# Full recommendation tower in raw Bass: index gather, DRAM restaging, two interaction layers with symmetric pair folding, and the top MLP

A Trainium2 kernel in raw Bass, reviewed for correctness before it was run.

## The reference

~~~python
import numpy as np
import jax
import jax.numpy as jnp
def _softmax(x, axis=-1):
    return jax.nn.softmax(x, axis=axis)
def _gelu(x):
    return jax.nn.gelu(x, approximate=True)
def _silu(x):
    return jax.nn.silu(x)
def _sigmoid(x):
    return jax.nn.sigmoid(x)
def _layernorm(x, axis=-1, eps=1e-05):
    m = jnp.mean(x, axis=axis, keepdims=True)
    v = jnp.var(x, axis=axis, keepdims=True)
    return (x - m) / jnp.sqrt(v + eps)
def _scatter_add(tgt, idx, src, axis=0):
    return tgt.at[idx].add(src)
def _segment_sum(src, seg, n):
    return jax.ops.segment_sum(src, seg, n)
kernel_name = 'mk_dlrm_tower_d1_rec_r8_a5d795'
def setup_inputs(seed: int=0):
    np.random.seed(seed)
    _w = jnp.asarray
    def _rec_inputs():
        import jax
        import jax.numpy as jnp
        _tk = jax.random.key(seed)
        dense_ctx = jax.random.normal(jax.random.fold_in(_tk, 190), (1024, 16), jnp.float32)
        ids = jnp.stack([jax.random.randint(jax.random.fold_in(_tk, 200 + f), (1024,), 0, v, jnp.int32) for f, v in enumerate([12500, 125000, 1250, 125000, 1000, 12500, 1000, 125000, 1000, 12500, 1250, 1250, 1250, 1000, 12500, 1000, 1000, 12500, 1000, 1250, 1000, 1250, 1250, 1250, 1000, 1000, 1000, 1250, 12500, 1000, 1250, 1250])], axis=1)
        tbl_0 = 0.05 * jax.random.normal(jax.random.fold_in(_tk, 500 + 0), (12500, 64), jnp.float32)
        tbl_1 = 0.05 * jax.random.normal(jax.random.fold_in(_tk, 500 + 1), (125000, 64), jnp.float32)
        tbl_2 = 0.05 * jax.random.normal(jax.random.fold_in(_tk, 500 + 2), (1250, 64), jnp.float32)
        tbl_3 = 0.05 * jax.random.normal(jax.random.fold_in(_tk, 500 + 3), (125000, 64), jnp.float32)
        tbl_4 = 0.05 * jax.random.normal(jax.random.fold_in(_tk, 500 + 4), (1000, 64), jnp.float32)
        tbl_5 = 0.05 * jax.random.normal(jax.random.fold_in(_tk, 500 + 5), (12500, 64), jnp.float32)
        tbl_6 = 0.05 * jax.random.normal(jax.random.fold_in(_tk, 500 + 6), (1000, 64), jnp.float32)
        tbl_7 = 0.05 * jax.random.normal(jax.random.fold_in(_tk, 500 + 7), (125000, 64), jnp.float32)
        tbl_8 = 0.05 * jax.random.normal(jax.random.fold_in(_tk, 500 + 8), (1000, 64), jnp.float32)
        tbl_9 = 0.05 * jax.random.normal(jax.random.fold_in(_tk, 500 + 9), (12500, 64), jnp.float32)
        tbl_10 = 0.05 * jax.random.normal(jax.random.fold_in(_tk, 500 + 10), (1250, 64), jnp.float32)
        tbl_11 = 0.05 * jax.random.normal(jax.random.fold_in(_tk, 500 + 11), (1250, 64), jnp.float32)
        tbl_12 = 0.05 * jax.random.normal(jax.random.fold_in(_tk, 500 + 12), (1250, 64), jnp.float32)
        tbl_13 = 0.05 * jax.random.normal(jax.random.fold_in(_tk, 500 + 13), (1000, 64), jnp.float32)
        tbl_14 = 0.05 * jax.random.normal(jax.random.fold_in(_tk, 500 + 14), (12500, 64), jnp.float32)
        tbl_15 = 0.05 * jax.random.normal(jax.random.fold_in(_tk, 500 + 15), (1000, 64), jnp.float32)
        tbl_16 = 0.05 * jax.random.normal(jax.random.fold_in(_tk, 500 + 16), (1000, 64), jnp.float32)
        tbl_17 = 0.05 * jax.random.normal(jax.random.fold_in(_tk, 500 + 17), (12500, 64), jnp.float32)
        tbl_18 = 0.05 * jax.random.normal(jax.random.fold_in(_tk, 500 + 18), (1000, 64), jnp.float32)
        tbl_19 = 0.05 * jax.random.normal(jax.random.fold_in(_tk, 500 + 19), (1250, 64), jnp.float32)
        tbl_20 = 0.05 * jax.random.normal(jax.random.fold_in(_tk, 500 + 20), (1000, 64), jnp.float32)
        tbl_21 = 0.05 * jax.random.normal(jax.random.fold_in(_tk, 500 + 21), (1250, 64), jnp.float32)
        tbl_22 = 0.05 * jax.random.normal(jax.random.fold_in(_tk, 500 + 22), (1250, 64), jnp.float32)
        tbl_23 = 0.05 * jax.random.normal(jax.random.fold_in(_tk, 500 + 23), (1250, 64), jnp.float32)
        tbl_24 = 0.05 * jax.random.normal(jax.random.fold_in(_tk, 500 + 24), (1000, 64), jnp.float32)
        tbl_25 = 0.05 * jax.random.normal(jax.random.fold_in(_tk, 500 + 25), (1000, 64), jnp.float32)
        tbl_26 = 0.05 * jax.random.normal(jax.random.fold_in(_tk, 500 + 26), (1000, 64), jnp.float32)
        tbl_27 = 0.05 * jax.random.normal(jax.random.fold_in(_tk, 500 + 27), (1250, 64), jnp.float32)
        tbl_28 = 0.05 * jax.random.normal(jax.random.fold_in(_tk, 500 + 28), (12500, 64), jnp.float32)
        tbl_29 = 0.05 * jax.random.normal(jax.random.fold_in(_tk, 500 + 29), (1000, 64), jnp.float32)
        tbl_30 = 0.05 * jax.random.normal(jax.random.fold_in(_tk, 500 + 30), (1250, 64), jnp.float32)
        tbl_31 = 0.05 * jax.random.normal(jax.random.fold_in(_tk, 500 + 31), (1250, 64), jnp.float32)
        _rk = jax.random.fold_in(_tk, 7)
        W_top1 = 0.0693375 * jax.random.normal(jax.random.fold_in(_tk, 801), (208, 512), jnp.float32)
        W_top2 = 0.0441942 * jax.random.normal(jax.random.fold_in(_tk, 802), (512, 256), jnp.float32)
        W_top3 = 0.0625 * jax.random.normal(jax.random.fold_in(_tk, 803), (256, 1), jnp.float32)
        b_top1 = jnp.zeros((512,), jnp.float32)
        b_top2 = jnp.zeros((256,), jnp.float32)
        return (dense_ctx, ids, tbl_0, tbl_1, tbl_2, tbl_3, tbl_4, tbl_5, tbl_6, tbl_7, tbl_8, tbl_9, tbl_10, tbl_11, tbl_12, tbl_13, tbl_14, tbl_15, tbl_16, tbl_17, tbl_18, tbl_19, tbl_20, tbl_21, tbl_22, tbl_23, tbl_24, tbl_25, tbl_26, tbl_27, tbl_28, tbl_29, tbl_30, tbl_31, W_top1, b_top1, W_top2, b_top2, W_top3)
    dense_ctx, ids, tbl_0, tbl_1, tbl_2, tbl_3, tbl_4, tbl_5, tbl_6, tbl_7, tbl_8, tbl_9, tbl_10, tbl_11, tbl_12, tbl_13, tbl_14, tbl_15, tbl_16, tbl_17, tbl_18, tbl_19, tbl_20, tbl_21, tbl_22, tbl_23, tbl_24, tbl_25, tbl_26, tbl_27, tbl_28, tbl_29, tbl_30, tbl_31, W_top1, b_top1, W_top2, b_top2, W_top3 = _rec_inputs()
    def _L0_rec_setup():
        import jax, jax.numpy as jnp
        import numpy as np
        B, F, D = (256, 32, 64)
        LAYER_SIZE = (128, 128)
        def _cin_layer(h, x0, W, b):
            bsz, H, d = h.shape
            M = x0.shape[1]
            z = jnp.einsum('bhd,bmd->bhmd', h, x0).reshape(bsz, H * M, d)
            out = jnp.einsum('bcd,oc->bod', z, W) + b[None, :, None]
            return jax.nn.relu(out)
        key = jax.random.key(seed)
        k1, k2, k3 = jax.random.split(key, 3)
        inputs = jax.random.normal(k1, (B, F, D), dtype=jnp.float32)
        W0 = jax.random.normal(k2, (LAYER_SIZE[0], F * F), dtype=jnp.float32) * 0.03
        b0 = jnp.zeros((LAYER_SIZE[0],), dtype=jnp.float32)
        W1 = jax.random.normal(k3, (LAYER_SIZE[1], LAYER_SIZE[0] // 2 * F), dtype=jnp.float32) * 0.03
        b1 = jnp.zeros((LAYER_SIZE[1],), dtype=jnp.float32)
        return {'inputs': inputs, 'W0': W0, 'b0': b0, 'W1': W1, 'b1': b1}
    _L0_rec_all = _L0_rec_setup()
    _L0_rec_in = {k: v for k, v in _L0_rec_all.items() if k in ('W0', 'b0', 'W1', 'b1')}
    del _L0_rec_all
    return {'dense_ctx': dense_ctx, 'ids': ids, 'tbl_0': tbl_0, 'tbl_1': tbl_1, 'tbl_2': tbl_2, 'tbl_3': tbl_3, 'tbl_4': tbl_4, 'tbl_5': tbl_5, 'tbl_6': tbl_6, 'tbl_7': tbl_7, 'tbl_8': tbl_8, 'tbl_9': tbl_9, 'tbl_10': tbl_10, 'tbl_11': tbl_11, 'tbl_12': tbl_12, 'tbl_13': tbl_13, 'tbl_14': tbl_14, 'tbl_15': tbl_15, 'tbl_16': tbl_16, 'tbl_17': tbl_17, 'tbl_18': tbl_18, 'tbl_19': tbl_19, 'tbl_20': tbl_20, 'tbl_21': tbl_21, 'tbl_22': tbl_22, 'tbl_23': tbl_23, 'tbl_24': tbl_24, 'tbl_25': tbl_25, 'tbl_26': tbl_26, 'tbl_27': tbl_27, 'tbl_28': tbl_28, 'tbl_29': tbl_29, 'tbl_30': tbl_30, 'tbl_31': tbl_31, 'W_top1': W_top1, 'b_top1': b_top1, 'W_top2': W_top2, 'b_top2': b_top2, 'W_top3': W_top3, 'L0_rec_W0': _L0_rec_in['W0'], 'L0_rec_b0': _L0_rec_in['b0'], 'L0_rec_W1': _L0_rec_in['W1'], 'L0_rec_b1': _L0_rec_in['b1']}
def reference(dense_ctx, ids, tbl_0, tbl_1, tbl_2, tbl_3, tbl_4, tbl_5, tbl_6, tbl_7, tbl_8, tbl_9, tbl_10, tbl_11, tbl_12, tbl_13, tbl_14, tbl_15, tbl_16, tbl_17, tbl_18, tbl_19, tbl_20, tbl_21, tbl_22, tbl_23, tbl_24, tbl_25, tbl_26, tbl_27, tbl_28, tbl_29, tbl_30, tbl_31, W_top1, b_top1, W_top2, b_top2, W_top3, L0_rec_W0, L0_rec_b0, L0_rec_W1, L0_rec_b1):
    import jax
    import jax.numpy as jnp
    def _L0_rec_ref(inputs, W0, b0, W1, b1):
        import jax, jax.numpy as jnp
        import numpy as np
        B, F, D = (256, 32, 64)
        LAYER_SIZE = (128, 128)
        def _cin_layer(h, x0, W, b):
            bsz, H, d = h.shape
            M = x0.shape[1]
            z = jnp.einsum('bhd,bmd->bhmd', h, x0).reshape(bsz, H * M, d)
            out = jnp.einsum('bcd,oc->bod', z, W) + b[None, :, None]
            return jax.nn.relu(out)
        out0 = _cin_layer(inputs, inputs, W0, b0)
        half = LAYER_SIZE[0] // 2
        next_hidden = out0[:, :half, :]
        direct0 = out0[:, half:, :]
        direct1 = _cin_layer(next_hidden, inputs, W1, b1)
        result = jnp.concatenate([direct0, direct1], axis=1)
        return jnp.sum(result, axis=-1)
    e = jnp.stack([tbl_0[ids[:, 0]], tbl_1[ids[:, 1]], tbl_2[ids[:, 2]], tbl_3[ids[:, 3]], tbl_4[ids[:, 4]], tbl_5[ids[:, 5]], tbl_6[ids[:, 6]], tbl_7[ids[:, 7]], tbl_8[ids[:, 8]], tbl_9[ids[:, 9]], tbl_10[ids[:, 10]], tbl_11[ids[:, 11]], tbl_12[ids[:, 12]], tbl_13[ids[:, 13]], tbl_14[ids[:, 14]], tbl_15[ids[:, 15]], tbl_16[ids[:, 16]], tbl_17[ids[:, 17]], tbl_18[ids[:, 18]], tbl_19[ids[:, 19]], tbl_20[ids[:, 20]], tbl_21[ids[:, 21]], tbl_22[ids[:, 22]], tbl_23[ids[:, 23]], tbl_24[ids[:, 24]], tbl_25[ids[:, 25]], tbl_26[ids[:, 26]], tbl_27[ids[:, 27]], tbl_28[ids[:, 28]], tbl_29[ids[:, 29]], tbl_30[ids[:, 30]], tbl_31[ids[:, 31]]], axis=1)
    z = _L0_rec_ref(e, L0_rec_W0, L0_rec_b0, L0_rec_W1, L0_rec_b1)
    z = z.reshape(z.shape[0], -1)
    h = jnp.concatenate([z, dense_ctx], axis=1)
    h = jnp.maximum(h @ W_top1 + b_top1, 0.0)
    h = jnp.maximum(h @ W_top2 + b_top2, 0.0)
    y = h @ W_top3
    return y
_drawn_inputs = setup_inputs
def setup_inputs(seed=0):
    import zlib
    import numpy as np
    out = dict(_drawn_inputs(seed))
    spreads = {'b_top1': (0.0, 2.0),
     'b_top2': (0.0, 2.0),
     'L0_rec_b0': (0.0, 0.1),
     'L0_rec_b1': (0.0, 0.605)}
    factors = {'tbl_0': 8.0,
     'tbl_1': 8.0,
     'tbl_2': 8.0,
     'tbl_3': 8.0,
     'tbl_4': 8.0,
     'tbl_5': 8.0,
     'tbl_6': 8.0,
     'tbl_7': 8.0,
     'tbl_8': 8.0,
     'tbl_9': 8.0,
     'tbl_10': 8.0,
     'tbl_11': 8.0,
     'tbl_12': 8.0,
     'tbl_13': 8.0,
     'tbl_14': 8.0,
     'tbl_15': 8.0,
     'tbl_16': 8.0,
     'tbl_17': 8.0,
     'tbl_18': 8.0,
     'tbl_19': 8.0,
     'tbl_20': 8.0,
     'tbl_21': 8.0,
     'tbl_22': 8.0,
     'tbl_23': 8.0,
     'tbl_24': 8.0,
     'tbl_25': 8.0,
     'tbl_26': 8.0,
     'tbl_27': 8.0,
     'tbl_28': 8.0,
     'tbl_29': 8.0,
     'tbl_30': 8.0,
     'tbl_31': 8.0,
     'L0_rec_W0': 8.0,
     'L0_rec_W1': 7.944,
     'dense_ctx': 21.377}
    for name, (base, spread) in spreads.items():
        noise = np.random.default_rng([zlib.crc32(name.encode()), seed]).standard_normal(out[name].shape)
        drawn = base * np.exp(spread * noise) if base else spread * noise
        out[name] = jnp.asarray(drawn.astype(out[name].dtype))
    for name, factor in factors.items():
        out[name] = (out[name] * factor).astype(out[name].dtype)
    return out
~~~

## The kernel

A first version; none has passed the check yet.

The kernel gathers 16 samples of 32 embeddings per tile and restages them in DRAM as `xs`, with the first 16 fields repeated. It reloads them as one repeated copy and four rotated copies, so that field pairs lie on 128 partitions. Layer 0 uses the symmetry of the products: it adds mirrored weights, halves the diagonal and treats the half-turn pairs apart. Layer 1 multiplies the hidden rows with the same rotated copies through a ring of five product buffers. Five hand-synchronised engine streams overlap tile k+1 of layer 0 with tile k of layer 1, and a three-layer MLP runs at the end.

~~~python
import concourse.bass as bass
from concourse import mybir
from contextlib import ExitStack
VOCABS = [12500, 125000, 1250, 125000, 1000, 12500, 1000, 125000, 1000, 12500, 1250, 1250, 1250, 1000, 12500, 1000,
          1000, 12500, 1000, 1250, 1000, 1250, 1250, 1250, 1000, 1000, 1000, 1250, 12500, 1000, 1250, 1250]
P = 128
B = 1024
F = 32
D = 64
O = 128
HID = 64
CTX = 16
T1 = 512
T2 = 256
BS = 16
N = BS * D
NB = B // BS
BANK = 512
HALVES = N // BANK
R = 4
NT = 4
NHT = 4
UNIT = 2
RING = 5
U0 = NT // UNIT
U1 = NHT * NT // UNIT
US = U0 + U1
HALFTURN = F // 2
def build_tower(nc, table, ids, field_row, half_scale, w0_direct, w0_mirror, w0h_direct, w0h_mirror, w1,
                b0, b1, dense, wtop1, btop1, wtop2, btop2, wtop3, out):
    fp32 = mybir.dt.float32
    i32 = mybir.dt.int32
    ALU = mybir.AluOpType
    ACT = mybir.ActivationFunctionType
    AX = mybir.AxisListType.X
    ctx = ExitStack()
    with ctx:
        def sb(name, shape, dt=fp32):
            return ctx.enter_context(nc.sbuf_tensor(name, shape, dt))
        def pb(name, shape):
            return ctx.enter_context(nc.psum_tensor(name, shape, fp32))
        def sem(name):
            return ctx.enter_context(nc.semaphore(name))
        xs = nc.dram_tensor("xs", [NB, F + HALFTURN, N], fp32).ap()
        ids_sb = sb("ids_sb", [P, NB * 4], i32)
        row_of_field = sb("row_of_field", [P, 1], i32)
        rows = sb("rows", [P, NB * 4], i32)
        idx_now = [sb(f"idx_now{g}", [P, 4], i32) for g in range(2)]
        gathered = [sb(f"gathered{g}", [P, 4 * D]) for g in range(2)]
        base = [sb(f"base{b}", [P, 1, N]) for b in range(2)]
        rot = [sb(f"rot{b}", [P, NT, N]) for b in range(2)]
        lo_half = [sb(f"lo_half{b}", [HALFTURN, N]) for b in range(2)]
        hi_half = [sb(f"hi_half{b}", [HALFTURN, N]) for b in range(2)]
        hid = [sb(f"hid{b}", [P, NHT, N]) for b in range(2)]
        prods = sb("prods", [P, RING * UNIT, N])
        prod = [prods[:, u * UNIT:(u + 1) * UNIT, :] for u in range(RING)]
        prod_half = sb("prod_half", [HALFTURN, N])
        act0 = [sb(f"act0_{b}", [P, N]) for b in range(2)]
        act1 = [sb(f"act1_{b}", [P, N]) for b in range(2)]
        w0_sb = sb("w0_sb", [P, NT, O])
        w0m_sb = sb("w0m_sb", [P, NT, O])
        w0h_sb = sb("w0h_sb", [HALFTURN, O])
        w0hm_sb = sb("w0hm_sb", [HALFTURN, O])
        half_sb = sb("half_sb", [P, 1])
        w1_sb = sb("w1_sb", [P, NHT * NT, O])
        b0_sb = sb("b0_sb", [O, 1])
        b1_sb = sb("b1_sb", [O, 1])
        pooled0 = sb("pooled0", [P, B])
        pooled1 = sb("pooled1", [P, B])
        wt1a = sb("wt1a", [P, T1])
        wt1b = sb("wt1b", [P, T1])
        bt1 = sb("bt1", [P, T1 // P])
        wt2 = sb("wt2", [P, T1 // P, T2])
        bt2 = sb("bt2", [P, T2 // P])
        wt3 = sb("wt3", [P, T2 // P])
        top1 = prods[:, 0:T1 // P, :]
        top2 = prods[:, T1 // P:(T1 + T2) // P, :]
        y_sb = prods[0:1, (T1 + T2) // P, :]
        out0 = pb("out0", [O, N])
        out1 = [pb(f"out1_{b}", [O, N]) for b in range(2)]
        acc3 = pb("acc3", [P, 2, BANK])
        tops = [acc3[:, 0, :], acc3[:, 1, :]]
        ids_in = sem("ids_in")
        rows_ready = sem("rows_ready")
        idx_ready = sem("idx_ready")
        gather_done = [sem(f"gather_done{g}") for g in range(2)]
        store_done = [sem(f"store_done{g}") for g in range(2)]
        w0_in = sem("w0_in")
        w1_in = sem("w1_in")
        wtop_in = sem("wtop_in")
        w0_summed = sem("w0_summed")
        w0_ready = sem("w0_ready")
        zeroed = sem("zeroed")
        x_loaded = [sem(f"x_loaded{b}") for b in range(2)]
        hid_loaded = [sem(f"hid_loaded{b}") for b in range(2)]
        prod_ready = sem("prod_ready")
        prod_used = sem("prod_used")
        half_ready = sem("half_ready")
        half_used = sem("half_used")
        act0_ready = sem("act0_ready")
        act1_ready = sem("act1_ready")
        pooled0_done = sem("pooled0_done")
        pooled1_done = sem("pooled1_done")
        top_ready = sem("top_ready")
        top_read = sem("top_read")
        y_ready = sem("y_ready")
        y_out = sem("y_out")
        X_DMAS = 1 + NT + 2
        HID_DMAS = 6
        block = ctx.enter_context(nc.Block())
        def wait(eng, s, value):
            if not isinstance(value, int) or value > 0:
                eng.wait_ge(s, value)
        @block.sync
        def _(sp):
            sp.dma_start(ids_sb[:, :], ids).then_inc(ids_in, 16)
            sp.dma_start(row_of_field[:, :], field_row).then_inc(ids_in, 16)
            for dst, src in ((w0_sb, w0_direct), (w0m_sb, w0_mirror)):
                sp.dma_start(dst[:, :, :], src).then_inc(w0_in, 16)
            for dst, src in ((w0h_sb, w0h_direct), (w0hm_sb, w0h_mirror), (half_sb, half_scale), (b0_sb, b0)):
                sp.dma_start(dst[:, :], src).then_inc(w0_in, 16)
            def store(k, g, nth):
                sp.wait_ge(gather_done[g], nth * 64)
                lower = xs[k, 0:F, :].rearrange("m (b c) -> (m b) c", c=4 * D)
                upper = xs[k, F:F + HALFTURN, :].rearrange("m (b c) -> (m b) c", c=4 * D)
                sp.dma_start(lower, gathered[g][:, :]).then_inc(store_done[g], 16)
                sp.dma_start(upper, gathered[g][0:HALFTURN * 4, :]).then_inc(store_done[g], 16)
            def load(k, b, nth):
                wait(sp, prod_ready, (k - 1) * US + U0)
                wait(sp, half_ready, k - 1)
                sp.wait_ge(store_done[b], nth * 32)
                tile = xs[k, 0:F, :]
                row = N
                for r in range(1):
                    src = bass.AP(tensor=tile.tensor, offset=tile.offset, ap=[[row, F], [0, R], [1, N]])
                    sp.dma_start(base[b][:, 0, :], src).then_inc(x_loaded[b], 16)
                for t in range(NT):
                    first = xs[k, R * t:F, :]
                    src = bass.AP(tensor=first.tensor, offset=first.offset, ap=[[row, F], [row, R], [1, N]])
                    sp.dma_start(rot[b][:, t, :], src).then_inc(x_loaded[b], 16)
                sp.dma_start(lo_half[b][:, :], xs[k, 0:HALFTURN, :]).then_inc(x_loaded[b], 16)
                sp.dma_start(hi_half[b][:, :], xs[k, HALFTURN:F, :]).then_inc(x_loaded[b], 16)
            store(0, 0, 1)
            load(0, 0, 1)
            sp.dma_start(w1_sb[:, :, :], w1).then_inc(w1_in, 16)
            sp.dma_start(b1_sb[:, :], b1).then_inc(w1_in, 16)
            store(1, 1, 1)
            load(1, 1, 1)
            sp.wait_ge(zeroed, 1)
            sp.dma_start(pooled0[0:CTX, :], dense).then_inc(wtop_in, 16)
            sp.dma_start(wt1a[0:CTX, :], wtop1[HID + O:HID + O + CTX, :]).then_inc(wtop_in, 16)
            sp.dma_start(wt1a[HID:P, :], wtop1[0:HID, :]).then_inc(wtop_in, 16)
            sp.dma_start(wt1b[:, :], wtop1[HID:HID + O, :]).then_inc(wtop_in, 16)
            sp.dma_start(bt1[:, :], btop1).then_inc(wtop_in, 16)
            sp.dma_start(wt2[:, :, :], wtop2).then_inc(wtop_in, 16)
            sp.dma_start(bt2[:, :], btop2).then_inc(wtop_in, 16)
            sp.dma_start(wt3[:, :], wtop3).then_inc(wtop_in, 16)
            store(2, 0, 2)
            with sp.Fori(1, NB // 2 - 1) as j:
                load(j * 2, 0, j + 1)
                store(j * 2 + 1, 1, j + 1)
                load(j * 2 + 1, 1, j + 1)
                store(j * 2 + 2, 0, j + 2)
            load(NB - 2, 0, NB // 2)
            store(NB - 1, 1, NB // 2)
            load(NB - 1, 1, NB // 2)
            sp.wait_ge(y_ready, 2)
            sp.dma_start(out, y_sb[:, :]).then_inc(y_out, 16)
            sp.wait_ge(y_out, 16)
        @block.gpsimd
        def _(pool):
            pool.wait_ge(ids_in, 32)
            nc.gpsimd.tensor_tensor(rows[:, :], ids_sb[:, :], row_of_field[:, 0:1].to_broadcast([P, NB * 4]),
                                    ALU.add).then_inc(rows_ready, 1)
            def pick(k, g):
                nc.gpsimd.tensor_copy(idx_now[g][:, :], rows[:, bass.ds(k * 4, 4)]).then_inc(idx_ready, 1)
            def gather(k, g, before, more=True):
                wait(pool, store_done[g], before * 32)
                if more:
                    wait(pool, gather_done[1 - g], (before + g) * 64)
                    pool.wait_ge(idx_ready, k + 1)
                    pick(k + 1, 1 - g)
                else:
                    pool.wait_ge(idx_ready, k + 1)
                for s in range(4):
                    nc.gpsimd.indirect_dma_start(
                        out=gathered[g][:, s * D:(s + 1) * D], out_offset=None, in_=table,
                        in_offset=bass.IndirectOffsetOnAxis(ap=idx_now[g][:, s:s + 1], axis=0),
                    ).then_inc(gather_done[g], 16)
            pool.wait_ge(rows_ready, 1)
            pick(0, 0)
            gather(0, 0, 0)
            gather(1, 1, 0)
            with pool.Fori(1, NB // 2 - 1) as j:
                gather(j * 2, 0, j)
                gather(j * 2 + 1, 1, j)
            gather(NB - 2, 0, NB // 2 - 1)
            gather(NB - 1, 1, NB // 2 - 1, more=False)
        @block.vector
        def _(dve):
            dve.wait_ge(w0_in, 16 * 6)
            nc.vector.tensor_tensor(w0_sb[:, :, :], w0_sb[:, :, :], w0m_sb[:, :, :], ALU.add).then_inc(w0_summed, 1)
            nc.vector.tensor_tensor(w0h_sb[:, :], w0h_sb[:, :], w0hm_sb[:, :], ALU.add).then_inc(w0_ready, 1)
            dve.wait_ge(w0_summed, 1)
            nc.vector.tensor_scalar(w0_sb[:, 0, :], w0_sb[:, 0, :], half_sb[:, 0:1], None,
                                    ALU.mult).then_inc(w0_ready, 1)
            nc.vector.memset(pooled0[:, :], 0.0)
            nc.vector.memset(wt1a[:, :], 0.0).then_inc(zeroed, 1)
            def unit(index, slot, factor, t):
                wait(dve, prod_used, index - RING + 1)
                nc.vector.tensor_tensor(prod[slot][:, :, :], t, factor.to_broadcast([P, UNIT, N]),
                                        ALU.mult).then_inc(prod_ready, 1)
            def layer0(k, b, nth, index, slot):
                dve.wait_ge(x_loaded[b], nth * X_DMAS * 16)
                wait(dve, half_used, k)
                nc.vector.tensor_tensor(prod_half[:, :], lo_half[b][:, :], hi_half[b][:, :],
                                        ALU.mult).then_inc(half_ready, 1)
                for u in range(U0):
                    unit(index + u, (slot + u) % RING, base[b][:, 0:1, :], rot[b][:, UNIT * u:UNIT * (u + 1), :])
            def layer1(b, first, last, index, slot):
                for u in range(first, last):
                    h, tu = u // (NT // UNIT), u % (NT // UNIT)
                    unit(index + u - first, (slot + u - first) % RING, hid[b][:, h:h + 1, :],
                         rot[b][:, UNIT * tu:UNIT * (tu + 1), :])
            def pool0(k, b):
                dve.wait_ge(act0_ready, k + 1)
                nc.vector.tensor_reduce(pooled0[HID:P, bass.ds(k * BS, BS)],
                                        act0[b][HID:P, :].rearrange("p (s d) -> p s d", d=D), axis=AX,
                                        op=ALU.add).then_inc(pooled0_done, 1)
            def pool1(k, b):
                dve.wait_ge(act1_ready, k + 1)
                nc.vector.tensor_reduce(pooled1[:, bass.ds(k * BS, BS)],
                                        act1[b][:, :].rearrange("p (s d) -> p s d", d=D), axis=AX,
                                        op=ALU.add).then_inc(pooled1_done, 1)
            def step(k, b, nth, more=True, back=True):
                index = k * US + U0
                dve.wait_ge(hid_loaded[b], nth * HID_DMAS * 16)
                layer1(b, 0, U1 // 2, index, U0 % RING)
                if back:
                    pool1(k - 1, 1 - b)
                pool0(k, b)
                if more:
                    layer0(k + 1, 1 - b, nth + b, index + U1 // 2, (U0 + U1 // 2) % RING)
                    layer1(b, U1 // 2, U1, index + U1 // 2 + U0, (U0 + U1 // 2 + U0) % RING)
                else:
                    layer1(b, U1 // 2, U1, index + U1 // 2, (U0 + U1 // 2) % RING)
            layer0(0, 0, 1, 0, 0)
            step(0, 0, 1, back=False)
            step(1, 1, 1)
            with dve.Fori(1, NB // 2 - 1) as j:
                step(j * 2, 0, j + 1)
                step(j * 2 + 1, 1, j + 1)
            step(NB - 2, 0, NB // 2)
            step(NB - 1, 1, NB // 2, more=False)
            pool1(NB - 1, 1)
        @block.tensor
        def _(pe):
            def unit(index, slot, acc, weights, first, last):
                pe.wait_ge(prod_ready, index + 1)
                for t in range(UNIT):
                    for h in range(HALVES):
                        mm = nc.tensor.matmul(acc[:, h * BANK:(h + 1) * BANK], weights[:, t, :],
                                              prod[slot][:, t, h * BANK:(h + 1) * BANK],
                                              start=first and t == 0, stop=last and t == UNIT - 1)
                mm.then_inc(prod_used, 1)
            def layer0(k, index, slot):
                pe.wait_ge(half_ready, k + 1)
                wait(pe, act0_ready, k)
                for h in range(HALVES):
                    mm = nc.tensor.matmul(out0[:, h * BANK:(h + 1) * BANK], w0h_sb[:, :],
                                          prod_half[:, h * BANK:(h + 1) * BANK], start=True, stop=False)
                mm.then_inc(half_used, 1)
                for u in range(U0):
                    unit(index + u, (slot + u) % RING, out0, w0_sb[:, UNIT * u:UNIT * (u + 1), :],
                              False, u == U0 - 1)
            def layer1(b, first, last, index, slot):
                for u in range(first, last):
                    unit(index + u - first, (slot + u - first) % RING, out1[b],
                              w1_sb[:, UNIT * u:UNIT * (u + 1), :], u == 0, u == U1 - 1)
            def step(k, b, more=True):
                index = k * US + U0
                wait(pe, act1_ready, k - 1)
                layer1(b, 0, U1 // 2, index, U0 % RING)
                if more:
                    layer0(k + 1, index + U1 // 2, (U0 + U1 // 2) % RING)
                    layer1(b, U1 // 2, U1, index + U1 // 2 + U0, (U0 + U1 // 2 + U0) % RING)
                else:
                    layer1(b, U1 // 2, U1, index + U1 // 2, (U0 + U1 // 2) % RING)
            pe.wait_ge(w0_ready, 2)
            layer0(0, 0, 0)
            pe.wait_ge(w1_in, 32)
            step(0, 0)
            step(1, 1)
            with pe.Fori(1, NB // 2 - 1) as j:
                step(j * 2, 0)
                step(j * 2 + 1, 1)
            step(NB - 2, 0)
            step(NB - 1, 1, more=False)
            pe.wait_ge(wtop_in, 16 * 8)
            pe.wait_ge(pooled0_done, NB)
            pe.wait_ge(pooled1_done, NB)
            n = 0
            def group(terms, rows_):
                nonlocal n
                if n >= 2:
                    pe.wait_ge(top_read, n - 1)
                for c, (w, x) in enumerate(terms):
                    mm = nc.tensor.matmul(tops[n % 2][0:rows_, :], w, x, start=c == 0, stop=c == len(terms) - 1)
                mm.then_inc(top_ready, 1)
                n += 1
            for s in range(2):
                cols = slice(s * BANK, (s + 1) * BANK)
                for m in range(T1 // P):
                    group([(wt1a[:, m * P:(m + 1) * P], pooled0[:, cols]),
                           (wt1b[:, m * P:(m + 1) * P], pooled1[:, cols])], P)
            for s in range(2):
                cols = slice(s * BANK, (s + 1) * BANK)
                pe.wait_ge(top_read, (s + 1) * (T1 // P))
                for m in range(T2 // P):
                    group([(wt2[:, c, m * P:(m + 1) * P], top1[:, c, cols]) for c in range(T1 // P)], P)
            for s in range(2):
                cols = slice(s * BANK, (s + 1) * BANK)
                pe.wait_ge(top_read, 2 * (T1 // P) + (s + 1) * (T2 // P))
                group([(wt3[:, c:c + 1], top2[:, c, cols]) for c in range(T2 // P)], 1)
        @block.scalar
        def _(act):
            def relu0(k, b, nth):
                act.wait_ge(prod_used, U0 if isinstance(k, int) and k == 0 else k * US - U1 // 2 + U0)
                wait(act, pooled0_done, k - 1)
                if not (isinstance(nth, int) and nth == 1):
                    act.wait_ge(hid_loaded[b], (nth - 1) * HID_DMAS * 16)
                nc.scalar.activation(act0[b][:, :], out0[:, :], ACT.Relu, bias=b0_sb[:, 0:1]).then_inc(act0_ready, 1)
                act.wait_ge(act0_ready, k + 1)
                wait(act, prod_ready, (k - 1) * US + U0)
                for h in range(NHT):
                    s, q = h // 2, h % 2
                    for dst, src, rows_ in (((0, 0, F),) if q == 0 else
                                            ((0, HALFTURN, HALFTURN), (HALFTURN, 0, HALFTURN))):
                        rows_sb = act0[b][F * s + src:F * s + src + rows_, :]
                        part = rows_sb.ap[0][0]
                        act.dma_start(
                            hid[b][R * dst:R * (dst + rows_), h, :],
                            bass.AP(tensor=rows_sb.tensor, offset=rows_sb.offset, ap=[[part, rows_], [0, R], [1, N]]),
                        ).then_inc(hid_loaded[b], 16)
            def relu1(k, b, last=False):
                act.wait_ge(prod_used, k * US + U0 + (U1 if last else US))
                wait(act, pooled1_done, k - 1)
                nc.scalar.activation(act1[b][:, :], out1[b][:, :], ACT.Relu, bias=b1_sb[:, 0:1]).then_inc(act1_ready, 1)
            act.wait_ge(w0_in, 16 * 6)
            relu0(0, 0, 1)
            act.wait_ge(w1_in, 32)
            relu0(1, 1, 1)
            relu1(0, 0)
            relu0(2, 0, 2)
            relu1(1, 1)
            with act.Fori(1, NB // 2 - 1) as j:
                relu0(j * 2 + 1, 1, j + 1)
                relu1(j * 2, 0)
                relu0(j * 2 + 2, 0, j + 2)
                relu1(j * 2 + 1, 1)
            relu0(NB - 1, 1, NB // 2)
            relu1(NB - 2, 0)
            relu1(NB - 1, 1, last=True)
            act.wait_ge(wtop_in, 16 * 8)
            n = 0
            for layer, dst, bias, tiles in ((1, top1, bt1, T1 // P), (2, top2, bt2, T2 // P)):
                for s in range(2):
                    for m in range(tiles):
                        act.wait_ge(top_ready, n + 1)
                        nc.scalar.activation(dst[:, m, s * BANK:(s + 1) * BANK], tops[n % 2], ACT.Relu,
                                             bias=bias[:, m:m + 1]).then_inc(top_read, 1)
                        n += 1
            for s in range(2):
                act.wait_ge(top_ready, n + 1)
                nc.scalar.copy(y_sb[0:1, s * BANK:(s + 1) * BANK], tops[n % 2][0:1, :]).then_inc(y_ready, 1)
                n += 1
def kernel(**inputs):
    import numpy as np
    import concourse.bacc as bacc
    from concourse.bass_utils import run_bass_kernel_spmd
    f32 = np.dtype("float32")
    i32 = np.dtype("int32")
    a = {name: np.asarray(value) for name, value in inputs.items()}
    p = np.arange(P)
    i, r = p // R, p % R
    starts = np.concatenate([[0], np.cumsum(VOCABS)[:-1]]).astype(i32)
    field_row = starts[i].reshape(P, 1)
    half_scale = np.where(r == 0, 0.5, 1.0).astype(f32).reshape(P, 1)
    t = np.arange(NT)
    field = (i[:, None] + R * t[None, :] + r[:, None]) % F
    first = np.repeat(i[:, None], NT, axis=1)
    hq = np.arange(NHT)
    hidden = F * (hq // 2)[None, :] + (i[:, None] + HALFTURN * (hq % 2)[None, :]) % F
    chunk = hidden[:, :, None] * F + field[:, None, :]
    ih = np.arange(HALFTURN)
    ids = a["ids"].reshape(NB, 4, 4, F).transpose(3, 1, 0, 2).reshape(P, NB * 4)
    W0T = a["L0_rec_W0"].T
    W1T = a["L0_rec_W1"].T
    arrays = {
        "table": np.concatenate([a[f"tbl_{f}"] for f in range(F)], axis=0),
        "ids": ids,
        "field_row": field_row,
        "half_scale": half_scale,
        "w0_direct": W0T[first * F + field],
        "w0_mirror": W0T[field * F + first],
        "w0h_direct": W0T[ih * F + ih + HALFTURN],
        "w0h_mirror": W0T[(ih + HALFTURN) * F + ih],
        "w1": W1T[chunk].reshape(P, NHT * NT, O),
        "b0": a["L0_rec_b0"].reshape(O, 1),
        "b1": a["L0_rec_b1"].reshape(O, 1),
        "dense": a["dense_ctx"].T,
        "wtop1": a["W_top1"],
        "btop1": a["b_top1"].reshape(T1 // P, P).T,
        "wtop2": a["W_top2"].reshape(T1 // P, P, T2).transpose(1, 0, 2),
        "btop2": a["b_top2"].reshape(T2 // P, P).T,
        "wtop3": a["W_top3"].reshape(T2 // P, P).T,
    }
    arrays = {name: np.ascontiguousarray(v) for name, v in arrays.items()}
    nc = bacc.Bacc("TRN2", target_bir_lowering=False, num_devices=1)
    aps = {name: nc.dram_tensor(name, v.shape, mybir.dt.from_np(v.dtype), kind="ExternalInput").ap()
           for name, v in arrays.items()}
    y = nc.dram_tensor("y", (1, B), mybir.dt.from_np(f32), kind="ExternalOutput").ap()
    build_tower(nc, out=y, **aps)
    res = run_bass_kernel_spmd(nc, [arrays], core_ids=[0])
    return res.results[0]["y"].reshape(B, 1)
~~~

## The check

The check is the build for the chip, then a run in the instruction-level simulator with its race detector on. The run must end, and the outputs must be finite and agree with the reference within bounds. The ways it can end:

A. it passes
B. a data race: two accesses to the same memory (SBUF, PSUM or DRAM) that nothing orders, a PSUM bank conflict among them
C. a semaphore race: a wait that different increments can meet, or an increment or clear that is not ordered with a wait and can change what the wait sees
D. deadlock or hang: instructions wait on each other for ever, whether the build finds the cycle, the simulator stops, or the run times out
E. NaN or inf turns up in an output or on the way
F. wrong values: finite, but they differ from the reference by more than the check allows
G. a read of memory that was never written or still holds another tile's data, or an access out of bounds
H. the build refuses the kernel: no space, an operand or instruction that the hardware rules do not allow, or a check of the builder such as low-precision accumulation
I. the chip stops the program with an error

## The review, before the run

**Product ring.** A tile has 10 units and the ring has 5 slots, so the fixed slots 2, 1 and 3 in `step` match index % 5 for indices 10k+2, 10k+6 and 10k+8. DVE waits `prod_used >= index - RING + 1` and PE waits `prod_ready >= index + 1`. Both walk the units in the same order. The total is 2 + 63·10 + 8 = 640, and `relu1(last=True)` waits for 632 + 8 = 640.

**x buffers.** `load(k)` overwrites buffer b of tile k-2. It waits `prod_ready >= (k-1)*US + U0`, the end of step k-2 on DVE, and `half_ready >= k-1`. Seven DMAs match `X_DMAS`. The `nth + b` passed to `layer0` is right for both parities.

**hid and act0.** `relu0(k)` waits for `pooled0_done >= k-1`, for the previous six copies, and for `prod_ready >= (k-1)*US+U0` before its DMAs overwrite `hid[b]`. The DMAs wait on `act0_ready`. Its `prod_used` threshold is 10k-2, exactly the end of layer0(k).

**PSUM.** `out0`, `out1_0`, `out1_1` and `acc3` take 2 banks each, 8 in all. `out0` is rewritten after `act0_ready >= k`, `out1[b]` after `act1_ready >= k-1`. Each bank's group opens with one `start=True`, and groups open together lie in different banks. The `tops` banks alternate behind `top_read >= n-1`; the last two groups need 11 and 12 of 12.

**Gather and restage.** `gather_done[g]` rises by 64 per tile and `store_done[g]` by 32, and every wait is for a full sum. No later DMA on the same semaphore is in flight then. `idx_now[1-g]` is rewritten only after `gather_done[1-g] >= (before+g)*64`. Picks total 64. `xs[k]` is never reused.

**Deadlock.** ACT runs relu0(k+1) before relu1(k). DVE step(k+1) needs relu1(k) for `pool1`, and relu0(k+1) needs only layer0(k+1), which DVE issues in step(k). `load(1)` waits for two products that depend on `load(0)` alone. The tails at tiles 62 and 63 continue the loop counts for j = 1..30. No cycle found.

**Indices.** Rotation reads at most row 12+31+3 = 46 of 48. Offsets 0..15 plus the half-turn cover every unordered pair once, and 0.5 lands on r = 0, t = 0 only. For layer 1, q = 0 and q = 1 each cover 16 offsets of every hidden row, so 2048 products appear once. The `wtop1` rows 0:64, 64:192 and 192:208 match the concatenation order. Rows 16..63 of `pooled0` and `wt1a` are zeroed.

**Space and aliases.** SBUF comes to about 181 KiB per partition, under the roughly 208 KiB usable in the Trainium skill's "SBUF — State Buffer". `top1`, `top2` and `y_sb` alias `prods`; ACT writes them only after `top_ready`, which follows every ring matmul on PE.

**Numerics.** All arithmetic is fp32, and the index add has both inputs and the output in int32.

**Doubtful places.**

`memset(pooled0)` carries no increment. `zeroed` rides on the next memset, and the dense DMA into `pooled0[0:16]` relies on it. VectorE is a strict FIFO queue by the Trainium skill's "PSUM — Partial Sum Buffer", so the later completion should cover the earlier one. The code relies on the same rule where `mm.then_inc` follows several matmuls.

The replicating DMAs deserve the least trust. Their source is `[rows_, R, N]` built with `bass.AP`, and their destination is `[R*rows_, N]`. Element counts agree, and the SBUF source steps partitions only in dim 0, as the hardware demands. A builder that insists on equal shapes would refuse them. They also rely on `tile.offset` carrying the loop index.

Chances: A 0.70, B 0.08, C 0.03, D 0.03, E 0.01, F 0.04, G 0.02, H 0.08, I 0.01.

Forecast: A

## The result

The version passed the check.

## Why

The build accepted the kernel, the simulator ran to the end without a race report, and the outputs agreed. No earlier try and no ablation is shown, so the role of each line below comes from reading the code.

**Product ring.** A tile takes 10 units over 5 slots, and slot equals index mod 5 at every call. DVE waits `wait(dve, prod_used, index - RING + 1)`, so unit i is written only after unit i-5 has been consumed. A wait for `index - RING` would allow the overwrite one unit early (not run).

**Input buffers.** `load(k)` overwrites the copies of tile k-2 behind `wait(sp, prod_ready, (k - 1) * US + U0)`. DVE's step k-2 ends at product 10(k-2)+12, which is the same number. With `(k - 2) * US + U0` the DMA would land under products still being formed (not run).

**Gather offsets.** `gather(k)` refills `idx_now[1 - g]`, which the gather of tile k-1 reads. `wait(pool, gather_done[1 - g], (before + g) * 64)` covers that tile for both parities. Without `+ g`, odd tiles would wait only for tile k-3 (not run).

**DRAM restaging.** `store` waits for all four gathers (64). `load` waits for both stores (`nth * 32`). Each `xs[k]` is written once.

**PSUM.** All 8 banks are taken. `relu0(k)` waits for `prod_used` 10k-2 and `relu1(k)` for 10k+12 (10k+10 for the last tile, through `last=True`), the counts at which their sums are complete. Tile 0 needs the separate `U0`, because the general formula gives -2 there.

**Redundant guards.** Several waits follow from others. `relu0(k)` waits for `prod_ready` 10k-8 before its DMAs write `hid[b]`, yet its earlier `prod_used` wait already implies that count. PE's `wait(pe, act0_ready, k)` is implied as well: DVE's `pool0(k-1)` waits for it before the half product that PE awaits. These guards would not be the first to matter if one were lost.

**Weights.** DVE reads back its own sum after `dve.wait_ge(w0_summed, 1)`, and PE waits for `w0_ready` 2. `pooled0` and `wt1a` are zeroed before the DMAs that fill parts of them: `zeroed` rides on the second memset, and that later completion covers the earlier one.

**Pair algebra.** Offsets 0 to 15 plus the half-turn name each unordered pair once, and 0.5 falls only on r = 0, t = 0. In layer 1 the second hidden arrangement is turned by 16 rows, so two sets of 16 offsets make up all 32 fields. The agreement of the outputs supports this mapping.

**Replicated DMAs.** The build took the source patterns `[rows_, R, N]` against flat destinations. Had the dynamic slice not carried the loop index into `tile.offset`, tiles loaded inside the loop would have read the wrong `xs` row. The correct result speaks against that.

**Tail.** `top1`, `top2` and `y_sb` share `prods`, but ACT's first write waits for `top_ready`, which PE raises after all ring matmuls. The last two groups need `top_read` 11 and 12, and exactly 12 increments exist.

The run does not show the margin to the error bounds, nor which redundant waits could go.

## On a chip

A pass in the simulator does not settle the order between `memset(pooled0)`, which has no increment, and the dense DMA that waits for the next memset. The Trainium skill's "PSUM — Partial Sum Buffer" calls VectorE's queue strict FIFO, while "VectorE: DVE Perf Modes" warns that its drain is no data-visibility fence for a later same-engine read; neither page states this exact case. No chip run is shown.

## The review in hindsight

The forecast was right. What decided it was putting numbers on the waits: the ring slots against index mod 5, the load threshold against the end of DVE's step k-2, 640 products in total, and 12 `top_read` increments against the last two groups.

There are small flaws. The review credits the `prod_ready` wait in `relu0` with protecting `hid[b]`, though the `prod_used` wait before it already implies that, so the list does not separate the guards that carry weight from the spare ones. It gives the threshold as "10k-2, exactly the end of layer0(k)" without naming the special case for tile 0, where the formula would be negative.

It also says the matmul increments rest on "the same rule" as the two memsets. Matmul completion in program order is stated outright for TensorE, so the memset case rests on weaker ground. The replicating DMAs were fairly left as the main doubt; the accepted build and the correct values closed it for this check.

## What to carry to other kernels

In a hand-synchronised pipeline, write each threshold as a count of finished work and compare it with the last read of the buffer about to be overwritten, for both parities and for the first and last trips. Then see which waits are already implied by others: the ones with no second path deserve the closest reading. Where one increment stands for several instructions on an engine, check that the engine's completion order is actually stated.
